# A change to a kernel

A Trainium2 kernel in raw Bass. Each change is traced through the code before it is run; then its result is given, and at the end why.

## The inputs

From the reference program:

~~~python
kernel_name = 'mk_adj_preln_d1_adj_256_972561'
_drawn_inputs = setup_inputs
def setup_inputs(seed: int = 0):
    np.random.seed(seed)
    _w = jnp.asarray
    def _rec_inputs():
        import jax
        import jax.numpy as jnp
        _gk = jax.random.key(seed)
        x = -0.0005207 + 1.001 * jax.random.normal(jax.random.fold_in(_gk, 1), (8192, 256), jnp.float32)
        _a = jax.random.bernoulli(jax.random.fold_in(_gk, 2), 0.000976562, (8192, 8192))
        adj = _a.astype(jnp.int32)
        return x, adj
    x, adj = _rec_inputs()
    def _L0_gnn_setup():
        import jax, jax.numpy as jnp
        import numpy as np
        MIN_NORM = 1e-15
        EPS = 1e-07
        MASK_FILL = -9000000000000000.0
        def logmap0(x, c):
            K = 1.0 / c
            sqrtK = K ** 0.5
            y = x[:, 1:]
            y_norm = jnp.clip(jnp.linalg.norm(y, axis=-1, keepdims=True), MIN_NORM)
            theta = jnp.clip(x[:, :1] / sqrtK, 1.0 + EPS)
            res = sqrtK * jnp.arccosh(theta) * y / y_norm
            return jnp.concatenate([jnp.zeros_like(x[:, :1]), res], axis=1)
        def proj(x, c):
            K = 1.0 / c
            y = x[:, 1:]
            x0 = jnp.sqrt(K + jnp.sum(y * y, axis=-1, keepdims=True))
            return jnp.concatenate([x0, y], axis=1)
        def expmap0(u, c):
            K = 1.0 / c
            sqrtK = K ** 0.5
            x = u[:, 1:]
            x_norm = jnp.clip(jnp.linalg.norm(x, axis=-1, keepdims=True), MIN_NORM)
            theta = x_norm / sqrtK
            res = jnp.concatenate([sqrtK * jnp.cosh(theta), sqrtK * jnp.sinh(theta) * x / x_norm], axis=1)
            return proj(res, c)
        key = jax.random.key(seed)
        k1, k2, k3, k4, k5 = jax.random.split(key, 5)
        N, D_in, D_out = (8192, 256, 256)
        x = jax.random.normal(k1, (N, D_in), dtype=jnp.float32)
        adj = jax.random.randint(k2, (N, N), 0, 2, dtype=jnp.int32)
        W_gcn = jax.random.normal(k3, (D_in - 1, D_out - 1), dtype=jnp.float32)
        std_w = 1.414 * (2.0 / (D_out + D_out)) ** 0.5
        W_att = jax.random.normal(k4, (D_out, D_out), dtype=jnp.float32) * std_w
        std_a = 1.414 * (2.0 / (2 * D_out + 1)) ** 0.5
        a_att = jax.random.normal(k5, (2 * D_out, 1), dtype=jnp.float32) * std_a
        return {'x': x, 'adj': adj, 'k': 1, 'W_gcn': W_gcn, 'W_att': W_att, 'a_att': a_att}
    _L0_gnn_all = _L0_gnn_setup()
    _L0_gnn_in = {k: v for k, v in _L0_gnn_all.items() if k in ('W_gcn', 'W_att', 'a_att', )}
    del _L0_gnn_all
    return {
        "x": x,
        "adj": adj,
        "L0_gnn_W_gcn": _L0_gnn_in["W_gcn"],
        "L0_gnn_W_att": _L0_gnn_in["W_att"],
        "L0_gnn_a_att": _L0_gnn_in["a_att"],
    }
def setup_inputs(seed=0):
    import zlib
    import numpy as np
    out = dict(_drawn_inputs(seed))
    spreads = {}
    factors = {}
    for name, (base, spread) in spreads.items():
        noise = np.random.default_rng([zlib.crc32(name.encode()), seed]).standard_normal(out[name].shape)
        drawn = base * np.exp(spread * noise) if base else spread * noise
        out[name] = jnp.asarray(drawn.astype(out[name].dtype))
    for name, factor in factors.items():
        out[name] = (out[name] * factor).astype(out[name].dtype)
    return out
~~~

## The kernel

This version passes the check below. Parts that the changes do not touch are left out, as marked.

~~~python
import math
from contextlib import ExitStack
import concourse.bass as bass
from concourse import mybir
ALU = mybir.AluOpType
ACT = mybir.ActivationFunctionType
AX = mybir.AxisListType
F32 = mybir.dt.float32
BF16 = mybir.dt.bfloat16
F16 = mybir.dt.float16
U32 = mybir.dt.uint32
I32 = mybir.dt.int32
P = 128
QUAD = 4
B32 = P // QUAD
# ... lines 16 to 30 left out
def after(eng, sem, value):
    if not (isinstance(value, int) and value <= 0):
        eng.wait_ge(sem, value)
class Chain:
    def __init__(self, eng, sem, base):
        self.eng, self.sem, self.base, self.n = eng, sem, base, 0
    def __call__(self, ins):
        ins.then_inc(self.sem, 1)
        self.n += 1
        self.settle()
# ... lines 41 to 43 left out
    def settle(self, but=0):
        self.eng.wait_ge(self.sem, self.base + self.n - but)
def gnn_kernel(nc, x, adj, w_gcn, w_att, a_att, out):
    N, D = x.shape
    DH = D // P
    NQ = N // QUAD
    TILES = N // P
    PAIRS = TILES // 2
    CHUNKS = 8
    CT = TILES // CHUNKS
    CP = CT // 2
    IB = 512
    BLOCKS = N // IB
    G32 = IB // B32
    QTR = 4
    QN = NQ // QTR
    UNITS = 2 * QTR
    UT = TILES // UNITS
    UM = UT // 2
    SLOTS = 2 * UT
    RT = IB // P
    HB = 4
    with ExitStack() as ctx:
# ... lines 67 to 72 left out
        xz = sb("xz", [P, TILES * D], F32)
        xz_t = xz[:, :].rearrange("p (t d) -> p t d", d=D)
        LOADF = G32 * QN // 2
        NRAW = 2
        raw = [sb(f"raw{i}", [P, G32 * QN], BF16)[:, :] for i in range(NRAW)]
        raw += [xz[:, i * LOADF:(i + 1) * LOADF].bitcast(BF16) for i in range(QTR - NRAW)]
        rest = (QTR - NRAW) * LOADF
# ... lines 80 to 93 left out
        mT = [sb(f"mT{i}", [P, UM, G32, B32], U32) for i in range(2)]
# ... lines 95 to 106 left out
        (nsum, q0, ny2, zb, c_, r_, w_, beta, gs, gr, tmp64, tmp65, sd, d, half64) = [s64[:, i, :] for i in range(15)]
# ... lines 108 to 111 left out
        sc = sb("sc", [P, 24], F32)
        kappa, limit = sc[:, 15:16], sc[0:4, 14:15]
# ... lines 114 to 139 left out
        sums_ready = sem("sums_ready")
# ... lines 141 to 145 left out
        z_multiplied = sem("z_multiplied")
        z_copied = sem("z_copied")
# ... lines 148 to 157 left out
        y_root = sem("y_root")
# ... lines 159 to 165 left out
        v_chunk = sem("v_chunk")
# ... lines 167 to 171 left out
        h_squared = sem("h_squared")
        h_squared_a = sem("h_squared_a")
# ... lines 174 to 177 left out
        last_beta = sem("last_beta")
# ... lines 179 to 203 left out
        adj_loaded = [sem(f"adj_loaded{i}") for i in range(QTR)]
        is_set = sem("is_set")
# ... lines 206 to 222 left out
        stored = [sem(f"stored{i}") for i in range(2)]
        x_nodes = x.rearrange("(a m w e) d -> a w m (e d)", a=QUAD, w=B32, e=2)
        x_rows = x.rearrange("(b k p) d -> b p k d", k=RT, p=P)
        out_rows = out.rearrange("(b k p) d -> b p k d", k=RT, p=P)
        adj_v = adj.rearrange("(b g i) (a n) -> b a i g n", g=G32, i=B32, a=QUAD)
        WIDE_PRE = UT + 1
        N_NORM, N_NORM_WIDE, N_ROOT, N_SCALE, N_SIG, N_FIN = 18, 14, 12, 2, 2 * 4 + 11, 4
# ... lines 230 to 236 stand in the diff
            return sum(high_by_act(i) == by_act for i in range(t + 1))
        block = ctx.enter_context(nc.Block())
        @block.sync
        def _(sp):
            def load_x(c):
                for a in range(QUAD):
                    dst = xz_t[a * B32:(a + 1) * B32, bass.ts(c, CT), :]
                    sp.dma_start(dst.rearrange("p (m e) d -> p m (e d)", e=2),
                                 x_nodes[a, :, bass.ts(c, CP), :]).then_inc(x_loaded[c], 16)
# ... lines 246 to 253 left out
            for a in range(QUAD):
                dst = xz_t[a * B32:(a + 1) * B32, CT // 2:CT, :]
                sp.dma_start(dst.rearrange("p (m e) d -> p m (e d)", e=2),
                             x_nodes[a, :, CP // 2:CP, :]).then_inc(x_loaded[0], 16)
# ... lines 258 to 266 left out
            with sp.If(is_wide == 0):
# ... lines 268 to 270 left out
                with sp.Fori(0, BLOCKS // 2 - 1) as k:
# ... lines 272 to 275 left out
                for b in range(2):
                    store_rows(BLOCKS - 2 + b, b)
                for b in range(2):
                    sp.wait_ge(stored[b], 16 * (BLOCKS // 2))
            with sp.Else():
                sp.wait_ge(again_free, 1)
                for c in range(CHUNKS):
                    for a in range(QUAD):
                        dst = h32[a * B32:(a + 1) * B32, bass.ts(c, CT), :]
                        sp.dma_start(dst.rearrange("p (m e) d -> p m (e d)", e=2),
                                     x_nodes[a, :, bass.ts(c, CP), :]).then_inc(x_again, 16)
                sp.wait_ge(wide_free, 1)
                load_rows(0, 0)
                with sp.Fori(0, BLOCKS - 1) as j:
                    store_rows(j, 0)
                    sp.wait_ge(stored[0], 16 * (j + 1))
                    load_rows(j + 1, 0)
                store_rows(BLOCKS - 1, 0)
                sp.wait_ge(stored[0], 16 * BLOCKS)
        @block.gpsimd
        def _(pool):
            pool.memset(ident[:, :], 0.0).then_inc(ident_cleared, 1)
            pool.wait_ge(ident_cleared, 1)
# ... lines 299 to 318 stand in the diff
            with pool.Else():
                with pool.Fori(0, BLOCKS) as ib:
                    for q in range(QTR):
                        pool.wait_ge(wide_free, ib + 1)
                        load_adj(ib, q)
        @block.scalar
        def _(act):
            def h_tiles(n):
                after(act, h_transposed, n - (HB - 1))
                after(act, h_squared, n - (HB - 1))
                after(act, h_squared_a, n - (HB - 1))
                act.wait_ge(sums_ready, sums_count(n))
# ... lines 331 to 334 left out
            def h_square(n):
                t = 2 * n + 1
                act.wait_ge(h_ready, t + 1)
                after(act, h_squared_a, n)
                act.activation(junk_a[:, 0:D - 1], hb[n % HB][:, 1, 1:D], ACT.Square,
                               accum_out=ny2[:, t:t + 1]).then_inc(h_squared_a, 1)
# ... lines 341 to 345 left out
            def node_pair(n):
                hT_copy(n)
                if n + 2 < PAIRS:
                    h_tiles(n + 2)
                if n + 1 < PAIRS:
                    h_square(n + 1)
                if n == 21:
                    act.wait_ge(kappa2_ready, 1)
                    act.activation(kappa, sc[:, 13:14], ACT.Sqrt).then_inc(kappa_ready, 1)
                    act.wait_ge(var_ready, 1)
                    act.activation(sd, tmp64, ACT.Sqrt).then_inc(sd_ready, 1)
                    act.wait_ge(h_squared, AP)
                    act.wait_ge(h_squared_a, AP)
                    act.activation(ny2[:, A], ny2[:, A], ACT.Sqrt).then_inc(y_root, 1)
                if n == 23:
                    act.wait_ge(q_arg, 1)
                    act.activation(tmp64, tmp64, ACT.Sqrt).then_inc(q_root, 1)
                if n == 25:
                    act.wait_ge(acosh_arg, 1)
                    act.activation(c_, c_, ACT.Ln).then_inc(acosh_ready, 1)
                if n == 27:
                    weight_exp(A, 1)
                if n == 29:
# ... lines 369 to 376 stand in the diff
            def high_part(t):
                if high_by_act(t):
                    act.wait_ge(w_ready, 1 if t < A.stop else 2)
                    act.activation(g[:, t, 0, :], xz_t[:, t, :], ACT.Copy, scale=gr[:, t:t + 1])\
                       .then_inc(split_high_a, 1)
            def scale_unit(ib, u):
                n = ib * UNITS + u
                act.wait_ge(transposed, n + 1)
                first = isinstance(ib, int) and ib == 0
                if first:
                    act.wait_ge(beta_ready, 1 if u * UT < A.stop else 2)
                elif isinstance(ib, int) and ib == 1 and u == 0:
                    act.wait_ge(last_beta, 1)
                factor = first_beta if first else beta
# ... lines 391 to 396 stand in the diff
                        high_part((u + 1) * UT + j)
                    if not (first and u < 2):
                        act.wait_ge(multiplied, (n - 2) * UT + (j + 1))
                    act.activation(ms[:, (u % 2) * UT + j, :], src, ACT.Copy,
                                   scale=factor[:, u * UT + j:u * UT + j + 1]).then_inc(scaled, 1)
            def exp_rows(j, b):
                for k in range(RT):
# ... lines 404 to 432 left out
            def main(ib, b, prev, done=0):
                for u in range(done, UNITS):
                    scale_unit(ib, u)
                    if prev and u in rows:
                        rows[u](ib - 1, 1 - b)
            for a in range(QUAD):
                dst = xz_t[a * B32:(a + 1) * B32, 0:CT // 2, :]
                act.dma_start(dst.rearrange("p (m e) d -> p m (e d)", e=2),
                              x_nodes[a, :, 0:CP // 2, :]).then_inc(x_first, 16)
# ... lines 442 to 445 left out
            h_square(0)
            for n in range(PAIRS):
                node_pair(n)
            scale_unit(0, 0)
            weight_exp(B, 2)
            act.wait_ge(flag_ready, 1)
            is_wide = act.value_load(wide_flag[0:1, 0:1])
            with act.If(is_wide == 0):
                main(0, 0, False, done=1)
                main(1, 1, True)
                with act.Fori(0, BLOCKS // 2 - 1) as k:
                    for b in range(2):
                        main(2 * k + 2 + b, b, True)
                exp_square_rows(BLOCKS - 1, 1)
                for f in (ln_rows, tanh_rows, cosh_rows):
                    f(BLOCKS - 1, 1)
            with act.Else():
                act.wait_ge(x_again, 16 * QUAD * CHUNKS)
# ... lines 464 to 475 left out
                act.activation(n_, n2, ACT.Sqrt).then_inc(again_root, 1)
                with act.Fori(0, BLOCKS) as j:
# ... lines 478 to 486 left out
        def _(pe):
# ... lines 488 to 528 left out
            def cross(part):
                pe.wait_ge(extremes_ready, part)
                after(pe, extremes_copied, part - 1)
                pe.transpose(pm2[0:4, 0:P], sc[:, 0:4], ident[:, :]).then_inc(extremes_turned, 1)
            def spread(part):
                pe.wait_ge(extremes_set, 2 * part)
                pe.matmul(pm2[:, P:P + 2], ones[0:4, :], sc[0:4, 5:7], start=True, stop=True).then_inc(extremes_spread, 1)
            keep_warm(acc[0][1], 26)
            turn_weights()
            turn(0)
            join_weights()
            turn(1)
            pe.wait_ge(joined, 1)
# ... lines 542 to 554 stand in the diff
                pe.wait_ge(split, (u + 1) * UT)
                for t in range(u * UT, (u + 1) * UT):
                    for h in range(DH):
                        for part in range(2):
                            i = pe.matmul((pm, pm2)[h][:, 0:3], g[:, t, part, h * P:(h + 1) * P], cf[:, t, :],
                                          start=(t == 0 and part == 0), stop=(t == TILES - 1 and part == 1))
                i.then_inc(node_sum, 1)
            def spread_mean():
                pe.wait_ge(mean_set, 1)
                for h in range(DH):
                    i = pe.matmul(pm[:, D + h * P:D + (h + 1) * P], ones[:, :], diag[:, h, :], start=True, stop=True)
                i.then_inc(mean_spread, 1)
            def multiply(ib, b, u, first):
                for j in range(UT):
                    t = u * UT + j
                    if first:
# ... lines 571 to 579 stand in the diff
                            node_sums(u)
                        if u == UNITS - 1 and j == UT - 1:
                            spread_mean()
                    pe.wait_ge(scaled, ib * TILES + (t + 1))
                    for k in range(RT):
                        i = pe.matmul(acc[b][k][:, :], ms[:, t % SLOTS, k * P:(k + 1) * P],
# ... lines 586 to 594 stand in the diff
                    for j in range(UT):
                        t = u * UT + j
                        pe.wait_ge(scaled, ib * TILES + (t + 1))
                        i = pe.matmul(acc[b][k][:, :], ms[:, t % SLOTS, k * P:(k + 1) * P],
                                      g[:, t, :, :].rearrange("p s d -> p (s d)"),
                                      start=(t == 0), stop=(t == TILES - 1))
                    i.then_inc(row_summed, 1)
            def main(ib, b, last=False, done=0):
                for u in range(done, UNITS):
                    if last and u == UNITS - 1:
                        multiply_by_rows(ib, b, u)
                        continue
                    if u == 0 and isinstance(ib, int) and ib == 1:
                        pe.wait_ge(mean_ready, 1)
                    if u == 0 and not (isinstance(ib, int) and ib < 2):
                        pe.wait_ge(acc_read, (ib - 1) * RT)
                    multiply(ib, b, u, isinstance(ib, int) and ib == 0)
# ... lines 612 to 614 left out
            with pe.If(is_wide == 0):
                main(0, 0, done=1)
                main(1, 1)
                with pe.Fori(0, BLOCKS // 2 - 2) as k:
                    for b in range(2):
                        main(2 * k + 2 + b, b)
                main(BLOCKS - 2, 0)
                main(BLOCKS - 1, 1, last=True)
            with pe.Else():
# ... lines 624 to 639 left out
                with pe.Fori(0, BLOCKS) as j:
# ... lines 641 to 653 left out
        def _(dve):
            step = Chain(dve, v_step, 0)
            dve.memset(wg[0:1, 0, 0:D - 1], 0.0).then_inc(consts_set, 1)
            dve.memset(wg[:, :, D - 1:D], 0.0).then_inc(consts_set, 1)
            dve.memset(wa[3 * B32:P, 1, :], 0.0).then_inc(consts_set, 1)
            def fold_weights(h):
                if h == 0:
                    dve.wait_ge(att_loaded, 16 * 4)
                step.go(dve.scalar_tensor_tensor(out=junk_v[:, h, :], in0=wa[:, h, 0:D], scalar=1.0,
                                                 in1=a2b[:, :], op0=ALU.mult, op1=ALU.mult,
                                                 accum_out=sc[:, 8 + h:9 + h]))
            def fold_column():
                step.settle()
                dve.tensor_copy(wa[:, :, 0], sc[:, 8:10]).then_inc(folded, 1)
            def joined_copy():
                dve.wait_ge(prep_multiplied, 2)
                dve.tensor_copy(wg[:, :, F0:Z1], pm2[:, :].rearrange("p (h d) -> p h d", h=DH)).then_inc(joined, 1)
# ... lines 671 to 675 left out
            def column_bound():
                dve.wait_ge(w_summed, 1)
                dve.tensor_reduce(sc[:, 13:14], pm[:, 1:D], AX.X, ALU.max).then_inc(kappa2_ready, 1)
                step(dve.tensor_scalar(limit, ident[0:4, 2:3], WIDE_NORM - WIDE_T, WIDE_T, ALU.mult, ALU.add))
                step.go(dve.scalar_tensor_tensor(out=limit, in0=ident[0:4, 3:4], scalar=-(WIDE_T + Z_SAFE), in1=limit,
                                                 op0=ALU.mult, op1=ALU.add))
            own = Chain(dve, v_chunk, 0)
            def statistics(ts):
                for t in ts:
                    i = dve.bn_stats(st[:, t, :], xz_t[:, t, :])
                own.go(i)
            def mean_sums(ts):
                own.settle()
                cols = slice(ts[0], ts[-1] + 1)
                dve.scalar_tensor_tensor(out=nsum[:, cols], in0=st[:, cols, 1], scalar=-1.0, in1=st[:, cols, 4],
# ... lines 691 to 697 stand in the diff
                own.settle()
                own.go(dve.tensor_tensor(d, st[:, :, 1], st[:, :, 4], ALU.subtract))
                own.go(dve.scalar_tensor_tensor(out=tmp65, in0=st[:, :, 2], scalar=D * LN_EPS, in1=st[:, :, 5],
                                                op0=ALU.add, op1=ALU.add))
                own.settle(1)
                own(dve.tensor_tensor(d, d, d, ALU.mult))
                dve.scalar_tensor_tensor(out=tmp64, in0=tmp65, scalar=4.0 / D, in1=d, op0=ALU.mult, op1=ALU.add)\
                   .then_inc(var_ready, 1)
# ... lines 706 to 711 left out
            def h_square(n):
                h = hb[n % HB][:, 0, 1:D]
                dve.wait_ge(h_ready, 2 * n + 1)
                after(dve, h_squared, n - 1)
                dve.scalar_tensor_tensor(out=junk_v[:, n % 2, 0:D - 1], in0=h, scalar=1.0, in1=h,
                                         op0=ALU.mult, op1=ALU.mult, accum_out=ny2[:, 2 * n:2 * n + 1])\
                   .then_inc(h_squared, 1)
            def q_square():
                dve.wait_ge(sd_ready, 1)
                step(dve.reciprocal(tmp65, sd))
                step(dve.tensor_tensor(tmp65, tmp65, q0, ALU.mult))
                step(dve.tensor_scalar(tmp65, tmp65, -1.0, THETA_MIN - 1.0, ALU.add, ALU.max))
                dve.scalar_tensor_tensor(out=tmp64, in0=tmp65, scalar=2.0, in1=tmp65, op0=ALU.add, op1=ALU.mult)\
                   .then_inc(q_arg, 1)
            def q_sum():
                dve.wait_ge(q_root, 1)
                dve.scalar_tensor_tensor(out=c_, in0=tmp65, scalar=1.0, in1=tmp64, op0=ALU.add, op1=ALU.add)\
                   .then_inc(acosh_arg, 1)
            def y_scale(cs):
                dve.wait_ge(sd_ready, 1)
# ... lines 732 to 745 stand in the diff
                dve.wait_ge(kappa_ready, 1)
                step.go(dve.tensor_scalar(a_, c_, kappa, 1.0, ALU.mult, ALU.max))
            def angles(cs, part):
                dve.wait_ge(z_copied, cs.stop // 2)
                dve.wait_ge(z_bounded, cs.stop // 2)
                step.go(dve.scalar_tensor_tensor(out=ntv[:, cs], in0=r_[:, cs], scalar=-1.0, in1=xz_t[:, cs, 0],
                                                 op0=ALU.mult, op1=ALU.mult))
                dve.tensor_tensor(tv[:, cs], r_[:, cs], xz_t[:, cs, 0], ALU.mult).then_inc(tv_ready, 1)
                step.go(dve.scalar_tensor_tensor(out=low[:, cs], in0=r_[:, cs], scalar=-1.0, in1=zb[:, cs],
                                                 op0=ALU.mult, op1=ALU.mult))
                dve.wait_ge(tv_ready, part)
                step.settle()
            def den_column(cs):
                step.go(dve.reciprocal(xz_t[:, cs, 0], r_[:, cs]))
            def across(part):
                dve.wait_ge(extremes_turned, part)
                step(dve.tensor_reduce(sc[0:4, 4:5], pm2[0:4, 0:P], AX.X, ALU.max))
                dve.tensor_scalar(sc[0:4, 5:6], ident[0:4, 0:1], sc[0:4, 4:5], None, ALU.mult).then_inc(extremes_set, 1)
                dve.tensor_tensor(sc[0:4, 6:7], sc[0:4, 4:5], limit, ALU.is_gt).then_inc(extremes_set, 1)
            def top_bits(dst):
                step(dve.tensor_scalar(dst.bitcast(I32), pm2[:, P:P + 1], TOP_SLOPE, TOP_BITS, ALU.mult, ALU.add))
            def top_power(dst):
                step(dve.tensor_scalar(dst.bitcast(I32), dst.bitcast(I32), EXP_MASK, None, ALU.bitwise_and))
            def weights(cs, part):
                dve.wait_ge(w_exp, part)
                step(dve.tensor_tensor(half64[:, cs], a_[:, cs], w_[:, cs], ALU.mult))
                step(dve.tensor_scalar(beta[:, cs].bitcast(I32), half64[:, cs].bitcast(I32), EXP_MASK, None,
                                       ALU.bitwise_and))
                step(dve.tensor_scalar(half64[:, cs].bitcast(I32), beta[:, cs].bitcast(I32), -1.0, INVERSE_BITS,
                                       ALU.mult, ALU.add))
                step(dve.tensor_tensor(gs[:, cs], w_[:, cs], half64[:, cs], ALU.mult))
                dve.tensor_tensor(gr[:, cs], gs[:, cs], r_[:, cs], ALU.mult).then_inc(w_ready, 1)
            def first_scale(cs):
                dve.tensor_scalar(first_beta[:, cs], beta[:, cs], sc[:, 16:17], None, ALU.mult).then_inc(beta_ready, 1)
            def root(own, dst, arg, half, rec):
                dve.tensor_scalar(dst.bitcast(I32), arg.bitcast(I32), 0.5, SQRT_MAGIC, ALU.mult, ALU.add)
                own(dve.tensor_scalar(half, arg, 0.5, None, ALU.mult))
                for _ in range(3):
                    own(dve.reciprocal(rec, dst))
                    own(dve.tensor_tensor(rec, rec, half, ALU.mult))
                    own(dve.scalar_tensor_tensor(out=dst, in0=dst, scalar=0.5, in1=rec, op0=ALU.mult, op1=ALU.add))
            def high_part(t):
                if not high_by_act(t):
                    dve.tensor_scalar(g[:, t, 0, :], xz_t[:, t, :], gr[:, t:t + 1], None, ALU.mult).then_inc(split_high, 1)
            def split_tiles(ts):
                for t in ts:
                    dve.wait_ge(w_ready, 1 if t < A.stop else 2)
                    high_part(t)
                for t in ts:
                    if high_by_act(t):
                        dve.wait_ge(split_high_a, highs(t, True))
                    else:
# ... lines 798 to 814 stand in the diff
                statistics(ts)
                mean_sums(ts)
# ... lines 817 to 838 stand in the diff
                        part = [t for t in ts if t // CT == c]
                        if part:
# ... lines 841 to 854 stand in the diff
                if n == 21:
                    q_square()
                if n == 23:
                    q_sum()
                    dve.wait_ge(y_root, 1)
                    y_scale(A)
                if n == 25:
                    clip_angles()
                    step(dve.tensor_tensor(r_[:, A], c_[:, A], d[:, A], ALU.mult))
# ... lines 864 to 869 stand in the diff
                    step(dve.tensor_copy(sc[:, 17:21], sc[:, 0:4]))
                if n == 29:
                    dve.wait_ge(extremes_spread, 1)
                    dve.tensor_scalar(sc[:, 16:17].bitcast(I32), pm2[:, P:P + 1], TOP_SLOPE, TOP_BITS,
                                      ALU.mult, ALU.add).then_inc(extremes_copied, 1)
                    dve.wait_ge(extremes_copied, 1)
# ... lines 876 to 897 stand in the diff
                for pair in range(ks[0], ks[-1], 2):
                    n_norm = N_NORM_WIDE if serial else N_NORM
                    own = Chain(dve, v_norm, j * n_norm + n_norm // 2 * (pair // 2))
                    two = (pair, pair + 1)
                    empty, den, rden = [e8[:, i, pair:pair + 2] for i in (1, 2, 3)]
                    for i, k in enumerate(two):
                        if serial:
# ... lines 905 to 908 left out
                    own.settle()
# ... lines 910 to 922 left out
                    if not serial:
                        for i, k in enumerate(two):
                            own.settle(0 if i else 1)
# ... lines 926 to 933 left out
                    own.settle()
# ... lines 935 to 962 left out
            def elu_norm(j):
# ... lines 964 to 967 left out
                root(own, e8[:, 7, :], e8[:, 4, :], e8[:, 11, :], e8[:, 15, :])
# ... lines 969 to 978 left out
            def sigmoid(j, b):
                own = Chain(dve, v_sig, j * N_SIG)
                for k in range(RT + 1):
# ... lines 982 to 984 left out
                    if k > 0:
                        own.settle(1 if k < RT else 0)
# ... lines 987 to 989 left out
                own.settle()
                own(dve.tensor_scalar(e8[:, 9, 0:RT], e8[:, 9, 0:RT], NORM_FLOOR2, None, ALU.max))
                root(own, e8[:, 8, 0:RT], e8[:, 9, 0:RT], e8[:, 14, 0:RT], e8[:, 15, 0:RT])
                dve.reciprocal(e8[:, 14, 0:RT], e8[:, 8, 0:RT]).then_inc(norm_ready, 1)
                assert own.n == N_SIG
            def finish(j, pair, b):
# ... lines 996 to 1003 left out
                own.settle(1)
# ... lines 1005 to 1011 left out
            def mean_row():
                dve.wait_ge(node_sum, UNITS)
                step(dve.tensor_reduce(sc[:, 10:11], pm[:, 0:3], AX.X, ALU.add))
                step(dve.tensor_reduce(sc[:, 11:12], pm2[:, 0:3], AX.X, ALU.add))
                dve.tensor_scalar(diag[:, 0, :], ident[:, :], sc[:, 10:11], 1.0 / N, ALU.mult, ALU.mult)
                dve.tensor_scalar(diag[:, 1, :], ident[:, :], sc[:, 11:12], 1.0 / N, ALU.mult, ALU.mult)\
# ... lines 1018 to 1021 left out
            def main(ib, pair, b, prev2):
                for u in range(UNITS):
                    turn_unit(ib, u)
                    if prev2 and u == 0:
                        finish(ib - 2, pair - 1, b)
                    if isinstance(ib, int) and ib == 1 and u == 1:
                        mean_row()
                    if u == 2:
                        normalise(ib - 1, 1 - b, (0, 1))
                    if u == 3:
                        normalise(ib - 1, 1 - b, (2, 3))
                    if u == 4:
                        elu(ib - 1, 1 - b)
                    if u == 5:
                        elu_norm(ib - 1)
                    if u == 6:
                        tanh_scale(ib - 1)
                    if u == 7:
                        sigmoid(ib - 1, 1 - b)
            dve.wait_ge(flag_ready, 1)
            is_wide = dve.value_load(wide_flag[0:1, 0:1])
            with dve.If(is_wide == 0):
                N_WIDE = QTR + 1 + 2 * UNITS + 2 * 2 * TILES + (TILES - 1) + 2
                def wide_block(j):
                    own = Chain(dve, v_wide, j * N_WIDE)
                    def turn_wide(u):
                        src = raw[u // 2].bitcast(U32).rearrange("p (g h m w) -> p h m g w", h=2, m=UM, w=B32)
                        own(dve.transpose(mT[0][:, :, :, :], src[:, u % 2]))
                    def logits(u, i):
                        mv = mT[0][:, :, :, :].bitcast(BF16)
                        edge = mv[:, i // 2, :, :].rearrange("p g (i e) -> p (g i) e", e=2)[:, :, i % 2]
                        t = u * UT + i
                        own(dve.tensor_scalar(fill, edge, 1.0, -MASK_FILL, ALU.subtract, ALU.mult))
# ... lines 1055 to 1061 stand in the diff
                        turn_wide(u)
                        for i in range(UT):
                            logits(u, i)
                            ins = dve.tensor_tensor(best, best, logit, ALU.max)
                            if u * UT + i < TILES - 1:
                                own(ins)
                    ins.then_inc(best_ready, 1)
                    dve.wait_ge(best_turned, j + 1)
                    own(dve.tensor_reduce(sc[:, 12:16], wide_turn[:, :].rearrange("p (k n) -> p k n", k=RT), AX.X, ALU.max))
                    for k in range(RT):
                        ins = dve.tensor_scalar(diag_top[:, k * P:(k + 1) * P], ident[:, :], sc[:, 12 + k:13 + k], None, ALU.mult)
# ... lines 1073 to 1075 left out
                    for u in range(UNITS):
                        turn_wide(u)
                        for i in range(UT):
                            t = u * UT + i
# ... lines 1080 to 1088 left out
                    tanh_scale(j)
                    sigmoid(j, 0)
                    finish(j, j, 0)
                def column_reciprocals():
                    step(dve.reciprocal(tmp65, gs))
                    step(dve.tensor_copy(cf[:, :, 0], tmp65))
                    step(dve.tensor_tensor(tmp65, tmp65, cf[:, :, 0], ALU.subtract))
                    step(dve.tensor_copy(cf[:, :, 1], tmp65))
# ... lines 1097 to 1110 stand in the diff
                        main(2 * k + 2 + b, k + 1, b, True)
                j = BLOCKS - 2
                finish(j, j // 2, 0)
                j = BLOCKS - 1
                for k in range(RT):
                    normalise_row(j, 1, k)
                    if k > 0:
                        elu_row(j, 1, k - 1)
                elu_row(j, 1, RT - 1)
                elu_norm(j)
                tanh_scale(j)
# ... lines 1122 to 1129 stand in the diff
                dve.wait_ge(v_step, columns_set)
                dve.sem_inc(again_free, 1)
                dve.wait_ge(again_root, 1)
                again = Chain(dve, v_again, 0)
                again(dve.tensor_scalar(n_, n_, NORM_FLOOR, None, ALU.max))
                again(dve.tensor_tensor(a_, r_, n_, ALU.mult))
                again(dve.reciprocal(tmp64, a_))
                again(dve.tensor_scalar(a_, a_, ACOSH_MIN, None, ALU.max))
                again(dve.tensor_tensor(tmp64, tmp64, a_, ALU.mult))
                again(dve.tensor_tensor(tv, tv, tmp64, ALU.mult))
                again(dve.reciprocal(tmp64, n_))
                again(dve.tensor_tensor(r_, tmp64, a_, ALU.mult))
# ... lines 1142 to 1148 left out
                with dve.Fori(0, BLOCKS) as j:
# ... lines 1150 to 1166 left out
~~~

## The check

Each version is built for the chip and then run in the instruction-level simulator with its race detector on. The run must end, and the outputs must be finite and agree with the reference within bounds. A version can fail by a data race, a semaphore race, a deadlock, NaN or inf, wrong values, a read of memory that it has not written, or a refusal by the build. The simulator fills memory that was never written with NaN and refuses most reads of bytes that still belong to an earlier tile.

## Change 1, to the kernel above

~~~diff
--- before.py
+++ after.py
@@ -230,7 +230,7 @@
         A, B = slice(0, 40), slice(40, TILES)
         AP = A.stop // 2
         def sums_count(n):
-            return n + 1 if n < 2 else 3 + n // CP
+            return n + 1 if n < 2 else 3 + (n - 2) // 2 if n < 2 * CP else 4 + n // CP
         def high_by_act(t):
             return t < UT or (t >= 2 * UT and t % UM != UM - 1)
         def highs(t, by_act):
@@ -299,20 +299,28 @@
             pool.affine_select(out=ident[:, :], in_=ident[:, :], compare_op=ALU.not_equal, fill=1.0, base=0,
                                pattern=[[-1, P]], channel_multiplier=1).then_inc(consts_set, 1)
             pool.memset(ones[:, :], 1.0).then_inc(consts_set, 1)
-            def load_adj(ib, q):
+            def load_adj(ib, q, buf=None):
+                buf = q if buf is None else buf
                 for a in range(QUAD):
-                    dst = raw[q][a * B32:(a + 1) * B32, :].rearrange("p (g n) -> p g n", g=G32)
-                    pool.dma_start(dst, adj_v[ib, a, :, :, q * QN:(q + 1) * QN]).then_inc(adj_loaded[q], 16)
+                    dst = raw[buf][a * B32:(a + 1) * B32, :].rearrange("p (g n) -> p g n", g=G32)
+                    pool.dma_start(dst, adj_v[ib, a, :, :, q * QN:(q + 1) * QN]).then_inc(adj_loaded[buf], 16)
             pool.wait_ge(x_loaded[CHUNKS // 2], 16 * QUAD)
             for q in range(NRAW):
                 load_adj(0, q)
+            pool.wait_ge(transposed, 2)
+            load_adj(0, 2, buf=0)
             pool.wait_ge(flag_ready, 1)
             is_wide = pool.value_load(wide_flag[0:1, 0:1])
             with pool.If(is_wide == 0):
+                pool.wait_ge(transposed, 4)
+                load_adj(0, 3, buf=1)
                 for q in range(NRAW, QTR):
                     pool.wait_ge(split, (q - NRAW + 1) * (TILES // QTR))
-                    load_adj(0, q)
-                with pool.Fori(1, BLOCKS) as ib:
+                    load_adj(1, q)
+                for q in range(NRAW):
+                    pool.wait_ge(transposed, UNITS - 2 + 2 * q)
+                    load_adj(1, q)
+                with pool.Fori(2, BLOCKS) as ib:
                     for q in range(QTR):
                         pool.wait_ge(transposed, ib * UNITS + (2 * (q + 1) - UNITS))
                         load_adj(ib, q)
@@ -369,8 +377,9 @@
                     high_part(0)
                     high_part(1)
                 if n == 30:
-                    high_part(2)
-                    high_part(3)
+                    act.wait_ge(h_squared, PAIRS)
+                    act.wait_ge(h_squared_a, PAIRS)
+                    act.activation(ny2[:, B], ny2[:, B], ACT.Sqrt).then_inc(y_root, 1)
             def weight_exp(cs, part):
                 act.wait_ge(tv_ready, part)
                 act.activation(w_[:, cs], tv[:, cs], ACT.Exp).then_inc(w_exp, 1)
@@ -391,6 +400,9 @@
                 mv = mT[u % 2][:, :, :, :].bitcast(BF16)
                 for j in range(UT):
                     src = mv[:, j // 2, :, :].rearrange("p g (i e) -> p (g i) e", e=2)[:, :, j % 2]
+                    if first and u == 0 and j == 2:
+                        high_part(2)
+                        high_part(3)
                     if first and u == 0 and j >= UM:
                         high_part(j)
                     if first and 0 < u < UNITS - 1:
@@ -542,13 +554,13 @@
             for n in range(PAIRS):
                 if 1 < n + 1 < PAIRS:
                     turn(n + 1)
-                if n == 27:
-                    cross(1)
                 if n == 29:
                     spread(1)
                 mult(n)
-                if n == 1:
+                if n == 7:
                     column_norms()
+                if n == 27:
+                    cross(1)
             def node_sums(u):
                 if u == 0:
                     pe.wait_ge(cf_ready, 1)
@@ -571,9 +583,9 @@
                         if t == 0:
                             pe.wait_ge(z_copied, PAIRS - 1)
                             pe.wait_ge(z_bounded, PAIRS - 1)
-                        if t == 2:
+                        if t == 3:
                             cross(2)
-                        if t == 4:
+                        if t == 5:
                             spread(2)
                         pe.wait_ge(split, t + 1)
                         if u == UNITS - 1 and j == UM:
@@ -586,9 +598,10 @@
                                       g[:, t, :, :].rearrange("p s d -> p (s d)"),
                                       start=(t == 0), stop=(t == TILES - 1))
                     i.then_inc(multiplied, 1)
-                if first and u == 1:
-                    node_sums(0)
-                if first and 0 < u < UNITS - 1:
+                if first and u == 4:
+                    for v in range(u):
+                        node_sums(v)
+                if first and u in (4, 5, 6):
                     node_sums(u)
             def multiply_by_rows(ib, b, u):
                 for k in range(RT):
@@ -691,7 +704,7 @@
                                          op0=ALU.mult, op1=ALU.subtract).then_inc(sums_ready, 1)
             def times(c):
                 cols = slice(c * CT, (c + 1) * CT)
-                dve.wait_ge(sums_ready, 3 + c)
+                dve.wait_ge(sums_ready, sums_count((c + 1) * CP - 1))
                 own.go(dve.scalar_tensor_tensor(out=q0[:, cols], in0=xz_t[:, cols, 0], scalar=2.0, in1=nsum[:, cols],
                                                 op0=ALU.mult, op1=ALU.add))
             def variance():
@@ -732,14 +745,6 @@
                 step(dve.scalar_tensor_tensor(out=d[:, cs], in0=sd[:, cs], scalar=NORM_FLOOR, in1=ny2[:, cs],
                                               op0=ALU.mult, op1=ALU.max))
                 step.go(dve.reciprocal(d[:, cs], d[:, cs]))
-            def late_norms():
-                dve.wait_ge(h_squared, PAIRS)
-                dve.wait_ge(h_squared_a, PAIRS)
-                root(step, ny2[:, B], tmp64[:, B], half64[:, B], tmp65[:, B])
-            def late_floor():
-                dve.wait_ge(h_squared, PAIRS)
-                dve.wait_ge(h_squared_a, PAIRS)
-                step(dve.tensor_scalar(tmp64[:, B], ny2[:, B], 2.0 ** -120, None, ALU.max))
             def clip_angles():
                 dve.wait_ge(acosh_ready, 1)
                 step(dve.tensor_scalar(c_, c_, ACOSH_MIN, None, ALU.max))
@@ -798,17 +803,24 @@
                         dve.wait_ge(split_high, highs(t, False))
                     dve.scalar_tensor_tensor(out=g[:, t, 1, :], in0=xz_t[:, t, :], scalar=gr[:, t:t + 1],
                                              in1=g[:, t, 0, :], op0=ALU.mult, op1=ALU.subtract).then_inc(split, 1)
-            def turn_unit(ib, u, compare=True):
+            def buffer_of(ib, q):
+                return q % NRAW if isinstance(ib, int) and ib == 0 else q
+            def loads_of(ib, q):
+                return (q // NRAW + 1 if isinstance(ib, int) and ib == 0 else ib + NRAW if q < NRAW else ib) * (16 * QUAD)
+            def compare(ib, q):
+                buf = buffer_of(ib, q)
+                dve.wait_ge(adj_loaded[buf], loads_of(ib, q))
+                dve.tensor_scalar(raw[buf], raw[buf], 0.0, None, ALU.is_gt).then_inc(is_set, 1)
+            def turn_unit(ib, u, compared=False):
                 n = ib * UNITS + u
                 q = u // 2
-                if u % 2 == 0 and compare:
-                    dve.wait_ge(adj_loaded[q], (ib + 1) * (16 * QUAD))
-                    dve.tensor_scalar(raw[q], raw[q], 0.0, None, ALU.is_gt).then_inc(is_set, 1)
                 if u % 2 == 0:
+                    if not compared:
+                        compare(ib, q)
                     dve.wait_ge(is_set, ib * QTR + (q + 1))
                 if not (isinstance(ib, int) and ib == 0 and u < 2):
                     dve.wait_ge(scaled, (n - 1) * UT)
-                src = raw[q].bitcast(U32).rearrange("p (g h m w) -> p h m g w", h=2, m=UM, w=B32)
+                src = raw[buffer_of(ib, q)].bitcast(U32).rearrange("p (g h m w) -> p h m g w", h=2, m=UM, w=B32)
                 dve.transpose(mT[u % 2][:, :, :, :], src[:, u % 2]).then_inc(transposed, 1)
             dve.wait_ge(x_first, 16 * QUAD)
             for ts in (range(0, 2), range(2, CT // 2)):
@@ -817,22 +829,23 @@
             fold_weights(0)
             fold_weights(1)
             fold_column()
+            h_square(0)
             dve.wait_ge(x_loaded[0], 16 * QUAD)
-            statistics(range(CT // 2, CT))
+            statistics(range(CT // 2, CT - 2))
+            joined_copy()
+            statistics(range(CT - 2, CT))
             mean_sums(range(CT // 2, CT))
-            h_square(0)
             times(0)
-            joined_copy()
             h_square(1)
+            own.settle()
             counts = [4, 4, 0, 4, 4] + [3] * 14
             ends_at = [CT + sum(counts[:i + 1]) for i in range(len(counts))]
             for n in range(PAIRS):
                 z_copy(n)
                 if n == 20:
-                    dve.wait_ge(adj_loaded[0], 16 * QUAD)
-                    dve.tensor_scalar(raw[0], raw[0], 0.0, None, ALU.is_gt).then_inc(is_set, 1)
+                    compare(0, 0)
                 if n in (22, 24):
-                    turn_unit(0, (n - 22) // 2, compare=False)
+                    turn_unit(0, (n - 22) // 2, compared=True)
                 if n < len(counts):
                     ts = range(ends_at[n] - counts[n], min(ends_at[n], TILES))
                     for c in range(1, CHUNKS):
@@ -841,14 +854,17 @@
                             if part[0] % CT == 0:
                                 dve.wait_ge(x_loaded[c], 16 * QUAD)
                             statistics(part)
+                            if c == 1:
+                                mean_sums(part)
+                            elif part[-1] % CT == CT - 1:
+                                mean_sums(range(c * CT, (c + 1) * CT))
                             if part[-1] % CT == CT - 1:
-                                mean_sums(range(c * CT, (c + 1) * CT))
                                 times(c)
                 if n + 2 < PAIRS:
                     h_square(n + 2)
-                if n == 1:
+                if n == 5:
                     square_weights()
-                if n == 3:
+                if n == 9:
                     column_bound()
                 if n == 19:
                     variance()
@@ -864,6 +880,8 @@
                     angles(A, 1)
                     den_column(A)
                     dve.tensor_reduce(sc[:, 0:4], ends[:, :, A], AX.X, ALU.max).then_inc(extremes_ready, 1)
+                if n == 26:
+                    compare(0, 1)
                 if n == 27:
                     weights(A, 1)
                     across(1)
@@ -876,22 +894,22 @@
                     top_power(sc[:, 16:17])
                     first_scale(A)
                     split_tiles(range(0, 2))
-                    late_floor()
                 if n == 30:
-                    split_tiles(range(2, UM))
-                    late_norms()
+                    dve.wait_ge(y_root, 2)
                     y_scale(B)
                     step.settle()
                     step(dve.tensor_tensor(r_[:, B], c_[:, B], d[:, B], ALU.mult))
             angles(B, 2)
             step(dve.tensor_reduce(sc[:, 0:4], ends[:, :, B], AX.X, ALU.max))
             dve.tensor_tensor(sc[:, 0:4], sc[:, 0:4], sc[:, 17:21], ALU.max).then_inc(extremes_ready, 1)
+            split_tiles(range(2, UM))
             den_column(B)
             across(2)
+            split_tiles(range(UM, UM + 1))
             dve.wait_ge(extremes_spread, 2)
             dve.tensor_scalar(wide_flag[:, :], pm2[:, P + 1:P + 2], 0.5, None, ALU.is_gt).then_inc(flag_ready, 1)
             top_bits(sc[:, 7:8])
-            split_tiles(range(UM, UT))
+            split_tiles(range(UM + 1, UT))
             columns_set = step.base + step.n
             def normalise(j, b, ks, serial=False):
                 dve.wait_ge(multiplied, (j + 1) * TILES + (WIDE_PRE if serial else 0))
@@ -1055,7 +1073,7 @@
                         own(dve.scalar_tensor_tensor(out=logit, in0=edge, scalar=tv[:, t:t + 1], in1=fill,
                                                      op0=ALU.mult, op1=ALU.add))
                     for q in range(QTR):
-                        dve.wait_ge(adj_loaded[q], (j + (2 if q < NRAW else 1)) * (16 * QUAD))
+                        dve.wait_ge(adj_loaded[q], (j + (3, 2, 1, 1)[q]) * (16 * QUAD))
                         own(dve.tensor_scalar(raw[q], raw[q], 0.0, None, ALU.is_gt))
                     own(dve.memset(best, -3.0e38))
                     for u in range(UNITS):
@@ -1097,14 +1115,15 @@
                     dve.tensor_tensor(cf[:, :, 2], tmp65, cf[:, :, 1], ALU.subtract).then_inc(cf_ready, 1)
                 dve.wait_ge(v_step, columns_set)
                 split_tiles(range(UT, 2 * UT))
-                weights(B, 2)
-                first_scale(B)
-                column_reciprocals()
-                top_power(sc[:, 7:8])
-                dve.tensor_scalar(beta, beta, sc[:, 7:8], None, ALU.mult).then_inc(last_beta, 1)
                 for u in range(2, UNITS):
-                    turn_unit(0, u)
+                    turn_unit(0, u, compared=(u == 2))
                     split_tiles(range(u * UT, (u + 1) * UT))
+                    if u == 3:
+                        weights(B, 2)
+                        first_scale(B)
+                        column_reciprocals()
+                        top_power(sc[:, 7:8])
+                        dve.tensor_scalar(beta, beta, sc[:, 7:8], None, ALU.mult).then_inc(last_beta, 1)
                 main(1, 0, 1, False)
                 with dve.Fori(0, BLOCKS // 2 - 1) as k:
                     for b in range(2):
@@ -1122,8 +1141,8 @@
                 sigmoid(j, 1)
                 finish(j, j // 2, 1)
             with dve.Else():
-                for q in range(NRAW):
-                    dve.wait_ge(adj_loaded[q], 16 * QUAD)
+                dve.wait_ge(adj_loaded[0], 2 * 16 * QUAD)
+                dve.wait_ge(is_set, 2)
                 dve.wait_ge(transposed, 2)
                 dve.wait_ge(multiplied, WIDE_PRE)
                 dve.wait_ge(w_exp, 2)
~~~

### Trace

1. The diff, hunk by hunk.
 - `sums_count` gets finer thresholds on `sums_ready`.
 - Pool: `load_adj` takes `buf`. Block 0 quarters 2 and 3 now go to raw[0] and raw[1]; block 1 is loaded by hand and the Fori starts at 2. It touches `adj_loaded`, `transposed` and `split`.
 - ACT: at n == 30, `ny2[:, B]` gets a Sqrt and a second `y_root`; high_part(2) and (3) move into scale_unit(0,0) at j == 2.
 - PE: cross(1) follows mult(27), column_norms is at n == 7, cross(2) at t == 3, spread(2) at t == 5, and node_sums 0..3 come after unit 4 (banks of pm and pm2).
 - DVE: `times` threshold, late_norms removed, new compare/buffer_of/loads_of, prologue order, per-part mean_sums for c == 1, square_weights at n == 5, column_bound at n == 9, compare(0,1) at n == 26, split pieces moved around across(2), and weights(B,2) with its followers after u == 3. The wide branch gets new counts.

2. Sizes: TILES 64, CT 8, CP 4, UT 8, UM 4, UNITS 8, PAIRS 32, BLOCKS 16. QN = 512 and LOADF = 16*512/2 = 4096 words, which is 16 tiles of 256. So raw[2] lies over xz tiles 0..15 and raw[3] over 16..31, while raw[0] and raw[1] have their own space.

3. `sums_ready`: do the counts match? The prologue gives 1 (tiles 0,1), 2 (tiles 2,3) and 3 (tiles 4..7). In the loop, `counts` starts 4,4,0,4,4. So n=0 ends tiles 8..11 (4), n=1 ends 12..15 (5), and n=4 ends chunk 2 (6). sums_count: n=2,3 gives 3; 4,5 gives 4; 6,7 gives 5; 8 gives 4+2 = 6; 31 gives 11. The last chunk is the eleventh increment. `times(1)` waits for sums_count(7) = 5 and `times(7)` for 11. All agree.

4. Can the prologue or loop block on these? DVE h_square(n+2) needs ACT h_tiles(n+2). Pair 4 is needed at n=2 and summed at n=0; pair 8 is needed at n=6 and summed at n=4; pair 12 is needed at n=10, and chunk 3 ends at n=7 (27, 30, 33). The early h_square(0) needs h_ready 1, which needs sums_ready 1, already given. Its output junk_v[:, 0] follows fold_weights, whose steps `fold_column` settles. The early joined_copy needs PE join_weights after turn(0). The ACT prologue lines are partly left out, but tiles 0..3 are summed by then.

5. raw[0] for block 0: does load (0,2) overwrite bits still in use? Pool runs `pool.wait_ge(transposed, 2)`. The two increments come from turn_unit(0,0) and (0,1) at DVE n = 22 and 24, the only readers. For raw[1], `transposed` 4 covers units 2 and 3. Unit 4 compares raw[0] after adj_loaded[0] >= 128 and unit 6 compares raw[1] after adj_loaded[1] >= 128. Both values need the second group of four DMAs in full.

6. Block 1: load (1,2) waits split 16, so tiles 0..15 have had their low part, which itself waits for the high part on ACT or DVE. Load (1,3) waits split 32. Loads (1,0) and (1,1) wait transposed 6 and 8, which are units 4,5 and 6,7. Totals: adj_loaded[0] is 64, 128, 192, and loads_of(1,0) = 3*64 = 192. adj_loaded[2] is first 64 and loads_of(1,2) = 64. For block 2 they are 256 and 128. Middle block ib=8: 10*64 and 8*64. Last, ib=15: 17*64 and 15*64, equal to the loads made. The Fori at ib=2, q=0 waits 16+2-8 = 10, after unit 1 of block 1. No wait on `adj_loaded` can be met by a later load, because that load waits for the transposes behind the wait.

7. `is_set`: compare(0,0) gives 1 and compare(0,1) at n=26 gives 2. turn_unit(0,2) has compared=True and waits 2; unit 4 makes 3, unit 6 makes 4, and block 1 starts at 5 = 1*4+1. Consistent.

8. Square root on ACT: are all squares in ny2[:, B] there? DVE h_square(31) comes in iteration 29, so h_squared 32 is reached. ACT's h_square(31) precedes the n == 30 block, so h_squared_a is 32. The in-place Sqrt is fenced by both, and DVE `dve.wait_ge(y_root, 2)` precedes y_scale(B). A zero norm is floored by the `ALU.max` there. The removed waits of late_norms are thus replaced. Does iteration 29 of DVE depend on ACT 30? It needs extremes_spread 1, from PE after turn(30), which uses h_tiles(30) of ACT pair 28. No loop.

9. First pass: cross(1) needs extremes_ready 1 from before iteration 27, and mult(27) needs hT_copy(27), the first act of ACT pair 27. DVE across(1) waits afterwards. The sc[:, 0:4] columns are rewritten only after extremes_turned 1. No cycle.

10. Second pass, a candidate deadlock. DVE: extremes_ready 2, split 2 and 3, across(2), split 4, wait extremes_spread 2, flag, split 5..7. PE: t=0..2 need split 3, and ACT gives highs 2 and 3 at j == 2 with no wait on `multiplied`. At t=3 cross(2) comes before the wait for split 4. Then t=4 needs split 5, which DVE issues after across(2) and before waiting for the spread. At t=5 spread(2) waits extremes_set 4, given by across(2), and stands before the wait for split 6. The order interlocks properly. den_column(B) is settled by across(2)'s step before tiles 40 and up are read.

11. weights(B,2) after u == 3: who needs it earlier? ACT scale_unit(0,4) calls high_part(40..47) with w_ready 2, and scale_unit(0,5) waits beta_ready 2, as 40 is not below 40. DVE gives both before turn_unit(0,4). Tiles 32..39 need only w_ready 1. `beta` is scaled in place after first_scale(B) has read it, and block 0 reads first_beta. last_beta guards block 1.

12. node_sums: after unit 4 the PE runs v = 0..3 and then 4; later 5, 6, and 7 inside unit 7, eight in all and in tile order. The start flag in pm and pm2 is on t=0 only. cf_ready, from after u == 3, stands behind top_bits' read of pm2, so no DVE read meets a PE write in that bank. The Trainium skill's PSUM page says that two engines in one bank × quadrant at once raise an error; here the wait on cf_ready orders them. spread_mean still waits for mean_set, after all eight sums.

13. column_norms at n=7 has its squares from DVE n=5, and column_bound at n=9 follows; ACT wants kappa2_ready only at 21. The buffer of square_weights and the banks of mult are in lines left out, and no printed line shows a clash.

14. Wide branch: raw[0] has had two loads and raw[1] one, so the first wide waits of 3, 2, 1, 1 groups agree. is_set 2 shows that raw[1]'s first load landed.

15. Weighing: the riskiest new access is the DMA of block 0's third quarter into raw[0] while DVE works on the first. `pool.wait_ge(transposed, 2)` closes it, and loads_of keeps the counts. The tightest ordering, split tile 4 between across(2) and the spread wait, also closes. No fault was found, so the forecast is a pass, with the remaining doubt in the unseen buffers of square_weights.

Verdict before the run: it passes the check (chance of passing: 85 in 100).

### Result

The version passed the check. It also gave the right result on a Trainium2 chip.

## Why change 1 passed

A near version failed with a data race:

~~~text
RaceCondition: Single-core race (core 0)
WRITE(xz) without proper synchronization with prior op READ(xz) which is DVE instruction #20, but this WRITE is only synchronized with DVE instructions through #19.
Prior Instruction I-6764 : DVE TensorScalarPtr wait:S[sums_ready]>=3 out=[dt.float32@s64_set+64:[[1216, 128], [1, 8]]] in=[dt.float32@xz_set:[[16384, 128], [256, 8]], 2, dt.float32@s64_set:[[1216, 128], [1, 8]]] op0=AluOpType.mult reverse0=False op1=AluOpType.add reverse1=False apply_transpose=False is_tensor_scalar_addr=False is_scalar_tensor_tensor=True is_tensor_tensor_scan=False negate_second_output=False  update:S[v_chunk]++1
[cut]
~~~

From that version to this one:

~~~diff
--- before.py
+++ after.py
@@ -838,4 +838,5 @@
             times(0)
             h_square(1)
+            own.settle()
             counts = [4, 4, 0, 4, 4] + [3] * 14
             ends_at = [CT + sum(counts[:i + 1]) for i in range(len(counts))]
~~~

The easiest place to break is the prologue, where `times(0)` reads `xz_t[:, cols, 0]` of tiles 0 to 7 through `own.go`, which increments `v_chunk` without waiting. In the passing kernel `joined_copy()` stood after `times(0)`. Its `joined` increment, for which PE does `pe.wait_ge(joined, 1)`, likely carried the order on to the z results. The change puts `joined_copy()` before `times(0)`, so that signal no longer covers the read.

`z_copy(0)` comes next in the loop, before any further `mean_sums` settles the chain. Its body is left out; `angles` reads `xz_t[:, cs, 0]` after `z_copied`, so it likely writes z over xz.

The added `own.settle()` after `h_square(1)` waits for all `v_chunk` increments, `times(0)` included. The near version lacks only that line. Its message names the prior read: `wait:S[sums_ready]>=3`, eight elements of stride 256 in xz, `update:S[v_chunk]++1`. That is `times(0)`, DVE #20, with the write synchronised only through #19. The writer is cut from the message; likely it is `z_copy(0)`.

The rule comes from the message. The Trainium skill's VectorE page agrees only that DVE program order does not protect a same-engine read-after-write; it does not state this write-after-read case.

The trace in hindsight. No step decided this risk: step 1 omits `own.settle()`, and steps 3 and 4 count `sums_ready` and test blocking without asking what orders `times(0)`'s read of xz before the z write. The pass was forecast on other grounds, most of which recount correctly: `sums_ready` ends at 11, `is_set` reaches 4 in block 0, and the last `adj_loaded` counts are 17 and 15 groups.

Step 5 is false in "the only readers": `compare(0, 0)` also reads raw[0], and writes it in place; the `is_set` wait before the transposes covers it.

Step 13 rested on left-out lines for the buffer of `square_weights` and the banks; the pass settles that doubt for the checked run.

To carry over. When a signalling instruction such as `joined_copy()` is moved ahead of an unsettled read, check which later write to the same buffer relied on that signal to cover the read, and whether a wait such as `own.settle()` replaces it.
